# A change to a kernel

A Trainium2 kernel in raw Bass. Each change is traced through the code before it is run; then its result is given, and at the end why.

## The inputs

From the reference program:

~~~python
kernel_name = 'mk_flamingo_gated_d2_seqx_r8_7586e9'
~~~

The reference program's inputs, by name, type and shape:

~~~text
x: float32 [64, 64, 256]
ctx_512: float32 [64, 64, 64]
g_xattn: float32 [2]
g_ffn: float32 [2]
L0_ffn_gate_w: float32 [1024, 256]
L0_ffn_gate_b: float32 [1024]
L0_ffn_val_w: float32 [1024, 256]
L0_ffn_val_b: float32 [1024]
L0_ffn_out_w: float32 [256, 1024]
L0_ffn_out_b: float32 [256]
L1_xattn_Wq: float32 [2048, 256]
L1_xattn_w_kc_q: float32 [16, 128, 192]
L1_xattn_w_kc_kv: float32 [16, 128, 64]
L1_xattn_W_qr: float32 [16, 192, 64]
L1_xattn_W_kr: float32 [16, 64, 64]
L1_xattn_Wo: float32 [256, 2048]
L1_ffn_gate_w: float32 [8, 256]
L1_ffn_gate_b: float32 [8]
L1_ffn_bias: float32 [8]
L1_ffn_w1: float32 [8, 176, 256]
L1_ffn_b1: float32 [8, 176]
L1_ffn_w2: float32 [8, 256, 176]
L1_ffn_b2: float32 [8, 256]
~~~

## The kernel

This version passes the check below. Parts that the changes do not touch are left out, as marked.

~~~python
from contextlib import ExitStack
import numpy as np
import concourse.bass as bass
from concourse import mybir
ALU = mybir.AluOpType
ACT = mybir.ActivationFunctionType
AX = mybir.AxisListType
F32 = mybir.dt.float32
F16 = mybir.dt.float16
BF16 = mybir.dt.bfloat16
P = 128
BATCH, SEQ, D = 64, 64, 256
TILES = BATCH * SEQ // P
CD = 64
EPS = 1e-5
HID = 1024
# ... lines 17 to 21 left out
ROUND0 = 1536.0
MAGIC = float(2 ** 23 + 0x6600)
S_Q = 2.0 ** 6
S_X = 2.0 ** 8
# ... lines 26 to 51 left out
def build(nc, d, out, last_phase=4):
    with ExitStack() as ctx:
        def sb(name, shape, dt=F32):
            return ctx.enter_context(nc.sbuf_tensor(name, shape, dt))
        def sem(name):
            return ctx.enter_context(nc.semaphore(name))
        xs = sb("xs", [P, TILES, D])
# ... lines 59 to 61 left out
        gT = sb("gT", [P, 4])
        graw = sb("graw", [P, 4])
        g3s = sb("g3s", [P, 2])
# ... lines 65 to 70 stand in the diff
        lomask = sb("lomask", [P, 2, 8])
# ... lines 72 to 78 stand in the diff
        cosT = sb("cosT", [P, 2, SEQ])
        sinT = sb("sinT", [P, 2, SEQ])
# ... lines 81 to 89 left out
        gw16 = sb("gw16", [P, 2, 2, EXPERTS], F16)
        gb8 = sb("gb8", [P, 2, EXPERTS])
# ... lines 92 to 98 stand in the diff
            def __init__(self):
                self.at = 0
            def take(self, shape, dt=F32, rows=P):
# ... lines 102 to 109 left out
                if len(shape) > 1:
                    a = a.rearrange(f"p ({' '.join(names)}) -> p {' '.join(names)}",
# ... lines 112 to 144 stand in the diff
        sel3f = m0.take([EB, P], rows=24)
        selrf = m0.take([PAIRS1, P], rows=48)
# ... lines 147 to 156 left out
        m0c = Arena()
        m0c.at = m0d_at = max(m0.at, m0b.at)
        wraw = m0c.take([3, 8 * D])
        wabs = m0c.take([3, 1])
# ... lines 161 to 166 stand in the diff
        w2f = m0d.take([EB, D])
# ... lines 168 to 175 stand in the diff
        const_loads = [
            (graw[:, :], d["g"]), (idf[:, :], d["ident"]), (kvmask[:, :], d["kvmask"]), (rowhalf[:, :], d["rowhalf"]),
# ... lines 178 to 185 stand in the diff
        N_CONST = 16 * len(const_loads)
        N_X = 16 * 3
        m1 = Arena()
        ln1 = Norm(0, m1, S_Q)
        qA = m1.take([2, 2, 4, SEQ], F16)
        qB = m1.take([2, 2, 4, SEQ], F16)
        kA = m1.take([2, 2, 8, SEQ], F16)
# ... lines 193 to 224 stand in the diff
        kin = m3.take([2, 2, 2, SEQ])
# ... lines 226 to 248 left out
        D3 = 5
        m4 = Arena()
        ln4 = Norm(3, m4, S_X)
# ... lines 252 to 271 left out
        (e_tr, e_te, e_tl, e_hf, e_hh, e_sc, e_s1, e_rt, e_md, e_th, e_rk, e_cc, e_ct, e_cte, e_h, e_sl, e_cb2, e_hs, e_y, e_x, e_out) = (
             sem(f"e_{n}") for n in (
                 "tr", "te", "tl", "hf", "hh", "sc", "s1", "rt", "md", "th", "rk", "cc", "ct", "cte", "h", "sl", "cb2",
                 "hs", "y", "x", "out"))
        D4 = 5
# ... lines 277 to 279 left out
        def _(sp):
# ... lines 281 to 326 left out
            src = xs
# ... lines 328 to 336 left out
            sp.wait_ge(e_out, 16 * TILES)
        @block.gpsimd
        def _(g):
# ... lines 340 to 351 stand in the diff
                src = khT[:, bass.ts(t, 2), :]
                g.tensor_tensor(kA[:, p], src.unsqueeze(2).broadcast_to([P, 2, 8, SEQ]),
                                kvmask[:, :].unsqueeze(1).unsqueeze(3).broadcast_to([P, 2, 8, SEQ]), ALU.mult).then_inc(a_kx, 1)
                src = klT[:, bass.ts(t, 2), :]
                g.tensor_tensor(kB[:, p], src.unsqueeze(2).broadcast_to([P, 2, 8, SEQ]),
# ... lines 357 to 370 stand in the diff
                    return x.unsqueeze(2).broadcast_to([P, 2, 2, n])
                def table(x, n):
                    return x.unsqueeze(1).broadcast_to([P, 2, 2, n])
                def l_keys(t, p, used):
# ... lines 375 to 387 left out
                def l_values(t, p, used):
                    src = ctx2[:, bass.ts(t, 2), :]
# ... lines 390 to 401 left out
                    flat = vt1[:, p].rearrange("p b r n -> p b (r n)")
# ... lines 403 to 411 stand in the diff
            a.activation(gT[:, :], graw[:, :], ACT.Tanh).then_inc(tanh_done, 1)
            a.wait_ge(ld_kT, 32)
            a.activation(khT[:, :, :], kTf, ACT.Copy, scale=S_K).then_inc(k_hi, 1)
            for j in range(6):
                a.wait_ge(q_tr, j + 1)
                src = bank[j % 2][:, :].bitcast(BF16)
                if j < 4:
                    k, m = j // 2, j % 2
                    dst = wgv[:, m, k * HID:(k + 1) * HID]
                else:
                    m = j - 4
                    dst = wow[:, 4 * m:4 * m + 4, :]
# ... lines 424 to 441 left out
            def a_nmax(t, p, used):
                a.wait_ge(a_mt, t + 1)
                if used:
                    held(a, a_s, 4 * t - 4)
# ... lines 446 to 457 stand in the diff
                    held(a, a_s, 4 * t - 4)
                src = bank[0][0:64, :].rearrange("p (g b n) -> p g b n", g=4, b=2)
# ... lines 460 to 466 stand in the diff
                    a.wait_ge(f_tr, t + 1)
# ... lines 468 to 486 stand in the diff
                    a.wait_ge(l_tr, t + 1)
                    if used:
                        held(a, l_qa, 2 * t - 2)
                    a.activation(xT3[:, p, 0], bank[0][:, 0:2 * P].rearrange("p (c n) -> p c n", c=2), ACT.Copy).then_inc(l_te, 1)
                def l_qevac(j):
                    def f(t, p, used):
                        if used and j == 0:
                            held(a, l_s, 2 * t - 2)
                        a.wait_ge(l_qa, 2 * t + j + 1)
                        a.activation(qa[:, p, 0, 4 * j:4 * j + 4], bank[1][:, :].rearrange("p (c n) -> p c n", c=4),
                                     ACT.Copy, scale=S_L / (S_X * S_A)).then_inc(l_qe, 1)
                    return f
                def l_nmax(t, p, used):
# ... lines 500 to 516 left out
                def l_revac(b):
                    def f(t, p, used):
                        a.wait_ge(l_rb, 2 * t + b + 1)
                        if used:
                            held(a, l_c, 2 * t + b - 1)
                        elif t:
                            a.wait_ge(l_c, 2 * t + b - 1)
                        a.activation(rb3[:, b], bank[6][:, :], ACT.Copy).then_inc(l_re, 1)
                    return f
                def l_chigh(b):
                    def f(t, p, used):
                        if used and b == 0:
                            held(a, l_o, t - 1)
                        a.wait_ge(l_c, 2 * t + b + 1)
# ... lines 531 to 537 stand in the diff
                def e_tevac(t, p, used):
                    a.wait_ge(e_tr, t + 1)
# ... lines 540 to 542 left out
                def e_tanh(t, p, used):
# ... lines 544 to 547 left out
                def e_ctev(t, p, used):
# ... lines 549 to 553 left out
                def e_silu(c):
                    def f(t, p, used):
                        j0, j1 = CHUNKS4[c]
                        if used and c == 0:
                            held(a, e_hf, 3 * t - 3)
                        a.wait_ge(e_h, 3 * t + c + 1)
                        for j in range(j0, j1):
                            last = a.activation(sh4[:, p, j * P:(j + 1) * P], bank[3 + (p + c) % 2][:, (j - j0) * P:(j - j0 + 1) * P],
# ... lines 562 to 568 stand in the diff
            pe.wait_ge(consts_done, 1)
            pe.wait_ge(q_abs, 3)
            pe.matmul(bank[2][:, 0:3], ones_sum, wabs.rearrange("p a b -> p (a b)"), start=True, stop=True).then_inc(q_sum, 1)
            for j in range(6):
                if j >= 2:
                    pe.wait_ge(q_ev, j - 1)
                dst = bank[j % 2][:, :].bitcast(BF16)
# ... lines 576 to 627 left out
            def a_trans(t, p, used):
# ... lines 629 to 632 left out
                elif t:
                    pe.wait_ge(a_qe, 2 * t)
                    pe.wait_ge(a_ql, t)
                q = ln1.out[:, p, :].rearrange("n (g c) -> n g c", g=4)
# ... lines 637 to 646 stand in the diff
                    elif 4 * t + j >= 2:
# ... lines 648 to 653 stand in the diff
                    held(pe, a_nm, t)
                elif t:
                    pe.wait_ge(a_nm, t)
# ... lines 657 to 668 stand in the diff
                    elif 4 * t + j >= 2:
                        pe.wait_ge(a_exp, 4 * t + j - 1)
                    for c in range(2):
                        pair = 2 * (j % 2) + c
                        dst = bank[4 + j % 2][:, c * D:(c + 1) * D]
                        pe.matmul(dst, kA[:, p, b, 2 * pair:2 * pair + 2, :].rearrange("p k n -> p (k n)"),
                                  qA[:, p, b].rearrange("p g n -> p (g n)"), start=True, stop=False)
# ... lines 676 to 701 stand in the diff
                        pe.wait_ge(f_xe, t)
# ... lines 703 to 722 stand in the diff
                        held(pe, f_he, t)
                    elif t:
                        pe.wait_ge(f_he, t)
                    q = hm[:, p, :].bitcast(F16).rearrange("p (n two) -> p n two", two=2)[:, :, 0]
                    dst = bank[5][:, :].bitcast(F16)
                    for c in range(8):
                        last = pe.transpose(dst[:, c * P:(c + 1) * P], q[:, c * P:(c + 1) * P], id16[:, :])
                    last.then_inc(f_ht, 1)
# ... lines 731 to 743 stand in the diff
                    held(pe, ln3.xn, ln3.base + t + 1)
# ... lines 745 to 838 left out
                    def f(t, p, used):
                        if b == 0:
                            held(pe, l_vb, 2 * t + 2)
                        if used:
                            held(pe, l_c, 2 * t + b)
                        elif 2 * t + b:
                            pe.wait_ge(l_c, 2 * t + b)
                        for n, (vp, pp) in enumerate(((0, 0), (0, 1), (1, 0))):
                            last = pe.matmul(bank[5][:, :], vbd[:, p, vp, b], PT3[:, p, pp, b], start=(n == 0), stop=(n == 2))
                        last.then_inc(l_pv, 1)
# ... lines 849 to 938 left out
        def _(v):
# ... lines 940 to 980 left out
            v.scalar_tensor_tensor(w1T[:, 1], w1f, S_W1, w1T[:, 0], ALU.mult, ALU.subtract).then_inc(w_lo, 1)
# ... lines 982 to 1006 stand in the diff
                    held(v, a_s, 4 * t - 4)
                v.tensor_tensor(qA[64:128, p].rearrange("p b g n -> p g b n"),
# ... lines 1009 to 1024 stand in the diff
                def f_quant(t, p, used):
                    v.wait_ge(ln2.xn, ln2.base + t + 1)
                    v.tensor_reduce(gx[:, p, 0:1], ln2.out[:, p, :], AX.X, ALU.max, apply_absolute_value=True).then_inc(f_ab, 1)
                    v.wait_ge(f_ab, t + 1)
                    v.tensor_scalar(gx[:, p, 1:2], gx[:, p, 0:1], 1e-5, 1.0 / 127.0, ALU.max, ALU.mult).then_inc(f_c1, 1)
                    v.wait_ge(f_c1, t + 1)
                    v.reciprocal(gx[:, p, 2:3], gx[:, p, 1:2]).then_inc(f_c2, 1)
                    v.tensor_scalar(sg[:, p, :], gam[:, 0:2], gx[:, p, 1:2], None, ALU.mult).then_inc(f_sc, 1)
                    v.wait_ge(f_c2, t + 1)
# ... lines 1034 to 1070 stand in the diff
                for p in range(2):
                    v.memset(rr3[:, p], 0.0).then_inc(l_z, 1)
                v.wait_ge(l_z, 2)
                def l_max(j):
                    def f(t, p, used):
                        if used and j == 0:
                            held(v, l_mt, t - 1)
                        v.wait_ge(l_p1, 2 * t + j + 1)
                        v.tensor_reduce(mx3[:, p, 8 * j:8 * j + 8], bank[2][:, :].rearrange("p (k n) -> p k n", k=8),
                                        AX.X, ALU.max).then_inc(l_mx, 1)
                    return f
# ... lines 1082 to 1085 left out
                def l_qlow(j):
                    def f(t, p, used):
                        v.wait_ge(l_qe, 2 * t + j + 1)
                        v.scalar_tensor_tensor(qa[:, p, 1, 4 * j:4 * j + 4].rearrange("p k n -> p (k n)"), bank[1][:, :],
                                               S_L / (S_X * S_A), qa[:, p, 0, 4 * j:4 * j + 4].rearrange("p k n -> p (k n)"),
                                               ALU.mult, ALU.subtract).then_inc(l_ql, 1)
                    return f
                def l_plow(b):
                    def f(t, p, used):
                        v.wait_ge(l_ph, 2 * t + b + 1)
                        v.tensor_tensor(PT3[:, p, 1, b], PTf[:, b], PT3[:, p, 0, b], ALU.subtract).then_inc(l_pl, 1)
                    return f
# ... lines 1098 to 1107 left out
                    def f(t, p, used):
                        v.wait_ge(l_re, 2 * t + b + 1)
                        v.wait_ge(l_pv, 2 * t + b + 1)
                        v.scalar_tensor_tensor(cf[:, p, b], bank[5][:, :], S_C / (S_R * S_K), rb3[:, b],
                                               ALU.mult, ALU.mult).then_inc(l_c, 1)
                    return f
                def l_clow(b):
                    def f(t, p, used):
                        v.wait_ge(l_ch, 2 * t + b + 1)
                        half_b = slice(64 * b, 64 * b + 64)
                        v.tensor_tensor(cT[:, p, 1, :, half_b], cf[:, p, b].rearrange("p (k n) -> p k n", k=8),
                                        cT[:, p, 0, :, half_b], ALU.subtract).then_inc(l_cl, 1)
                    return f
# ... lines 1121 to 1128 stand in the diff
                v.wait_ge(l_x, TILES)
                def e_route(t, p, used):
# ... lines 1131 to 1172 left out
                def e_scale(c):
                    def f(t, p, used):
                        j0, j1 = CHUNKS4[c]
                        v.wait_ge(e_sl, 3 * t + c + 1)
                        v.wait_ge(e_cb2, 3 * t + c + 1)
                        v.scalar_tensor_tensor(hf[:, p, j0 * P:j1 * P], sh4[:, p, j0 * P:j1 * P], S_H, bank[5 + (p + c) % 2][:, 0:(j1 - j0) * P],
                                               ALU.mult, ALU.mult).then_inc(e_hf, 1)
                    return f
                def e_split(t, p, used):
# ... lines 1182 to 1185 left out
                    v.wait_ge(e_hh, t + 1)
                    v.tensor_tensor(hs[:, p, 1], hf[:, p], hs[:, p, 0], ALU.subtract).then_inc(e_hs, 1)
# ... lines 1188 to 1200 stand in the diff
    lomask[:64] = c["kvmask"][:64, None, :]
# ... lines 1202 to 1206 left out
    for pair in range(PAIRS1):
# ... lines 1208 to 1214 left out
    for pair in range(PAIRS1):
# ... lines 1216 to 1230 left out
def kernel(x, ctx_512, g_xattn, g_ffn, L0_ffn_gate_w, L0_ffn_gate_b, L0_ffn_val_w, L0_ffn_val_b, L0_ffn_out_w,
# ... lines 1232 to 1244 left out
        bg=np.asarray(L0_ffn_gate_b)[None, :], bv=np.asarray(L0_ffn_val_b)[None, :], bo=np.asarray(L0_ffn_out_b)[None, :],
# ... lines 1246 to 1259 left out
    out = nc.dram_tensor("out", (BATCH * SEQ, D), F32, kind="ExternalOutput").ap()
    build(nc, d, out, LAST_PHASE)
    got = run_bass_kernel_spmd(nc, [arrays], core_ids=[0])
    return got.results[0]["out"].reshape(BATCH, SEQ, D)
LAST_PHASE = 4
~~~

## The check

Each version is built for the chip and then run in the instruction-level simulator with its race detector on. The run must end, and the outputs must be finite and agree with the reference within bounds. A version can fail by a data race, a semaphore race, a deadlock, NaN or inf, wrong values, a read of memory that it has not written, or a refusal by the build. The simulator fills memory that was never written with NaN and refuses most reads of bytes that still belong to an earlier tile.

## Change 1, to the kernel above

~~~diff
--- before.py
+++ after.py
@@ -65,6 +65,7 @@
         idf = sb("idf", [P, P])
         id16 = sb("id16", [P, P], F16)
         idb = sb("idb", [P, P], BF16)
+        part = sb("part", [P, 2])
         half = sb("half", [P, 1])
         kvmask = sb("kvmask", [P, 8])
         rowhalf = sb("rowhalf", [P, 2])
@@ -72,7 +73,7 @@
         wgv = sb("wgv", [P, 2, 2 * HID], BF16)
         wow = sb("wow", [P, 8, D], BF16)
         gam = sb("gam", [P, 4])
-        bgv = sb("bgv", [P, 2, HID])
+        bgv = sb("bgv", [P, 2, HID], BF16)
         bo = sb("bo", [P, D])
         wA = sb("wA", [P, 2, 2, HEADS1 * CD], F16)
         wB = sb("wB", [P, 2, PAIRS1, D], F16)
@@ -92,7 +93,7 @@
         before = sb("before", [P, 8, 8])
         b2s = sb("b2s", [EXPERTS, D])
         sel3 = sb("sel3", [24, EB, P], BF16)
-        ARENA = 17 * 1024 + 256
+        ARENA = 18 * 1024
         arena = sb("arena", [P, ARENA])
         bank = [ctx.enter_context(nc.psum_tensor(f"bank{i}", [P, 512], F32)) for i in range(8)]
         class Arena:
@@ -112,33 +113,44 @@
                                     **dict(zip(names, shape)))
                 return a
         class Norm:
-            bn, agg, var, rstd, xn = (sem(f"ln_{n}") for n in ("bn", "agg", "var", "rstd", "xn"))
+            bn, agg, var, rstd, shift, xn = (sem(f"ln_{n}") for n in ("bn", "agg", "var", "rstd", "shift", "xn"))
             def __init__(self, ph, mem, scale):
                 self.scale = scale
                 self.base = ph * TILES
-                self.stat, self.mv, self.ve, self.rs = (
-                    mem.take([2, 6]), mem.take([2, 2]), mem.take([2, 1]), mem.take([2, 1]))
+                self.stat, self.mv, self.ve, self.rs, self.sh = (
+                    mem.take([2, 6]), mem.take([2, 2]), mem.take([2, 1]), mem.take([2, 1]), mem.take([2, 1]))
                 self.out = mem.take([2, D])
         passed = sem("passed")
         def held(eng, s, value):
             eng.wait_ge(s, value)
             eng.sem_inc(passed, 1)
-        def stats(v, ln, t, p):
+        def stats(v, ln, t, p, used):
+            if used:
+                v.wait_ge(ln.shift, ln.base + t - 1)
             v.bn_stats(ln.stat[:, p, :], xs[:, t, :]).then_inc(ln.bn, 1)
             held(v, ln.bn, ln.base + t + 1)
             v.bn_aggr(ln.mv[:, p, :], ln.stat[:, p, :]).then_inc(ln.agg, 1)
             v.wait_ge(ln.agg, ln.base + t + 1)
             v.tensor_scalar(ln.ve[:, p, :], ln.mv[:, p, 1:2], EPS, ln.scale ** -2, ALU.add, ALU.mult).then_inc(ln.var, 1)
-        def rstd(g, ln, t, p):
+        def rstd(g, ln, t, p, used):
             g.wait_ge(ln.var, ln.base + t + 1)
+            if used:
+                g.wait_ge(ln.xn, ln.base + t - 1)
             g.tensor_tensor(ln.rs[:, p, :], ln.ve[:, p, :], half[:, :], ALU.pow).then_inc(ln.rstd, 1)
-        def normalise(v, ln, t, p):
-            v.wait_ge(ln.rstd, ln.base + t + 1)
-            dst, src = ln.out[:, p, :], xs[:, t, :]
-            if ln is ln1:
-                dst = dst.rearrange("n (g k i) -> n k g i", k=8, g=4)
-                src = src.rearrange("n (k g i) -> n k g i", k=8, g=4)
-            v.tensor_scalar(dst, src, ln.mv[:, p, 0:1], ln.rs[:, p, :], ALU.subtract, ALU.mult).then_inc(ln.xn, 1)
+            held(g, ln.rstd, ln.base + t + 1)
+            g.tensor_scalar(ln.sh[:, p, :], ln.mv[:, p, 0:1], ln.rs[:, p, :], -1.0, ALU.mult, ALU.mult).then_inc(ln.shift, 1)
+        def normalise(ln, transposed):
+            def f(t, p, used):
+                a = nc.scalar
+                if used:
+                    held(a, transposed, t - 1)
+                a.wait_ge(ln.shift, ln.base + t + 1)
+                dst, src = ln.out[:, p, :], xs[:, t, :]
+                if ln is ln1:
+                    dst = dst.rearrange("n (g k i) -> n k g i", k=8, g=4)
+                    src = src.rearrange("n (k g i) -> n k g i", k=8, g=4)
+                a.activation(dst, src, ACT.Identity, scale=ln.rs[:, p, :], bias=ln.sh[:, p, :]).then_inc(ln.xn, 1)
+            return f
         m0 = Arena()
         kTf = m0.take([BATCH, SEQ])
         sel1f = m0.take([PAIRS1, P], rows=16)
@@ -161,6 +173,8 @@
         wqb = m0c.take([8 * D], BF16)
         rgam = m0c.take([4])
         ones_sum = m0c.take([P])
+        bgf = m0c.take([2, HID])
+        bgh = m0c.take([2, HID], BF16)
         m0d = Arena()
         m0d.at = m0d_at
         w1f = m0d.take([2, EXPERTS * EH])
@@ -168,8 +182,8 @@
         ld_const, ld_x, ld_kT, ld_w0, ld_w1 = (sem(n) for n in ("ld_const", "ld_x", "ld_kT", "ld_w0", "ld_w1"))
         consts_done, tanh_done, g_done = sem("consts_done"), sem("tanh_done"), sem("g_done")
         k_hi, k_lo, w_hi, w_lo, m_ah, m_bh = (sem(n) for n in ("k_hi", "k_lo", "w_hi", "w_lo", "m_ah", "m_bh"))
-        q_abs, q_sum, q_gam, q_rg, q_r1, q_r2, q_bf, q_tr, q_ev = (
-            sem(f"q_{n}") for n in ("abs", "sum", "gam", "rg", "r1", "r2", "bf", "tr", "ev"))
+        q_abs, q_sum, q_gam, q_rg, q_r1, q_r2, q_bf, q_tr, q_ev, q_bias = (
+            sem(f"q_{n}") for n in ("abs", "sum", "gam", "rg", "r1", "r2", "bf", "tr", "ev", "bias"))
         m_ld = [sem("m_ld0"), sem("m_ld1")]
         m_y, m_ye, m_z, m_ze, m_a, m_ae, m_b, m_be = (
             sem(f"m_{n}") for n in ("y", "ye", "z", "ze", "a", "ae", "b", "be"))
@@ -178,8 +192,8 @@
             (lomask[:, :, :], d["lomask"]), (sel1f, d["sel1"]), (sel3f, d["sel3"]), (selrf, d["selr"]), (cntf, d["cnt"]),
             (cosT[:, :, :], d["cosT"]), (sinT[:, :, :], d["sinT"]),
             (cosN[:, :, :], d["cosN"]), (sinN[:, :, :], d["sinN"]), (before[:, :, :], d["before"]),
-            (bo[:, :], d["bo"].broadcast_to([P, D])), (bgv[:, 0, :], d["bg"].broadcast_to([P, HID])),
-            (bgv[:, 1, :], d["bv"].broadcast_to([P, HID])),
+            (bo[:, :], d["bo"].broadcast_to([P, D])), (bgf[:, 0, :], d["bg"].broadcast_to([P, HID])),
+            (bgf[:, 1, :], d["bv"].broadcast_to([P, HID])), (part[:, :], d["part"]),
             (gb8[:, 0, :], d["gb"].broadcast_to([P, EXPERTS])), (gb8[:, 1, :], d["gbias"].broadcast_to([P, EXPERTS])),
             (b1c[:, :], d["b1"]), (b2s[:, :], d["b2"]), (gwT[:, :, :], d["gwT"]),
         ]
@@ -193,32 +207,35 @@
         kB = m1.take([2, 2, 8, SEQ], F16)
         mx1 = m1.take([2, 2, 16])
         PT1 = m1.take([2, 4, 512])
-        vx = m1.take([2, 8, 18])
+        vx = m1.take([2, 8, 32])
+        oT1 = m1.take([2, 4, P])
         rec1 = m1.take([2, 32, 1])
         att1 = m1.take([2, 32, 8])
-        (a_qt, a_qe, a_ql, a_kx, a_kb, a_p1, a_mx, a_mt, a_nm, a_s, a_exp, a_vx, a_pv, a_rec, a_att,
+        (a_qt, a_qe, a_ql, a_kx, a_kb, a_p1, a_mx, a_mt, a_nm, a_s, a_exp, a_vx, a_pv, a_oe, a_o, a_rec, a_att,
          a_x, a_vz) = (sem(f"a_{n}") for n in (
-             "qt", "qe", "ql", "kx", "kb", "p1", "mx", "mt", "nm", "s", "exp", "vx", "pv", "rec", "att",
+             "qt", "qe", "ql", "kx", "kb", "p1", "mx", "mt", "nm", "s", "exp", "vx", "pv", "oe", "o", "rec", "att",
              "x", "vz"))
-        D1 = 4
+        D1 = 5
         m2 = Arena()
         ln2 = Norm(1, m2, 1.0)
         gx = m2.take([2, 4])
         sg = m2.take([2, 2])
         xm = m2.take([2, D])
         xqT = m2.take([2, 2, P], BF16)
-        gate = m2.take([2, HID])
+        rpart = m2.take([2, 6], BF16)
+        rres = m2.take([2, 2])
+        rqT = m2.take([2, P], BF16, rows=6)
         val = m2.take([2, HID])
         sil = m2.take([2, HID])
         hm = m2.take([2, HID])
         gh = m2.take([2, 4])
         hqT = m2.take([2, 8, P], BF16)
-        yb = m2.take([2, D])
-        (f_ab, f_c1, f_c2, f_c3, f_sc, f_xm, f_tr, f_xe, f_gp, f_vp, f_g, f_v, f_sil, f_h, f_ha, f_h1, f_h2,
-         f_hm, f_ht, f_he, f_o, f_y, f_x) = (sem(f"f_{n}") for n in (
-             "ab", "c1", "c2", "c3", "sc", "xm", "tr", "xe", "gp", "vp", "g", "v", "sil", "h", "ha", "h1",
-             "h2", "hm", "ht", "he", "o", "y", "x"))
-        D2 = 4
+        xb = m2.take([2, D])
+        (f_ab, f_c1, f_c2, f_c3, f_sc, f_xm, f_rq, f_tr, f_xe, f_gp, f_vp, f_sil, f_h, f_ha, f_h1, f_h2,
+         f_hm, f_ht, f_he, f_o, f_xb, f_x) = (sem(f"f_{n}") for n in (
+             "ab", "c1", "c2", "c3", "sc", "xm", "rq", "tr", "xe", "gp", "vp", "sil", "h", "ha", "h1",
+             "h2", "hm", "ht", "he", "o", "xb", "x"))
+        D2 = 5
         m3 = Arena()
         ln3 = Norm(2, m3, S_X)
         xT3 = m3.take([2, 2, 2, P], F16)
@@ -340,12 +357,28 @@
             g.wait_ge(ld_const, N_CONST)
             g.wait_ge(ld_x, N_X)
             g.wait_ge(consts_done, 1)
+            g.wait_ge(q_rg, 1)
+            for k in range(2):
+                g.tensor_scalar(bgf[:, k], bgf[:, k], rgam[:, k:k + 1], None, ALU.mult).then_inc(q_bias, 1)
+            for n in range(2):
+                g.wait_ge(q_bias, 2 + 3 * n)
+                g.tensor_copy(bgh, bgf).then_inc(q_bias, 1)
+                g.wait_ge(q_bias, 3 + 3 * n)
+                g.tensor_scalar(bgh, bgh, part[:, n:n + 1], None, ALU.mult).then_inc(q_bias, 1)
+                g.wait_ge(q_bias, 4 + 3 * n)
+                g.tensor_tensor(bgf, bgf, bgh, ALU.add).then_inc(q_bias, 1)
+            g.wait_ge(q_bias, 8)
+            g.tensor_copy(bgv[:, :, :], bgf).then_inc(q_bias, 1)
             g.wait_ge(m_be, PAIRS1)
             g.wait_ge(m_ae, PAIRS1)
             g.wait_ge(w_lo, 2)
             for p in range(2):
+                g.memset(vx[:, p], 0.0).then_inc(a_vz, 1)
+            g.wait_ge(a_vz, 2)
+            for p in range(2):
                 g.tensor_copy(vx[:, p].rearrange("t n (k i) -> t n k i", k=2)[:, :, :, 8],
-                              rowhalf[:, :].unsqueeze(1).broadcast_to([P, 8, 2]))
+                              rowhalf[:, :].unsqueeze(1).broadcast_to([P, 8, 2])).then_inc(a_vz, 1)
+            g.wait_ge(a_vz, 4)
             def a_keys(t, p, used):
                 if used:
                     g.wait_ge(a_s, 4 * t - 4)
@@ -357,14 +390,33 @@
                                 lomask[:, :, :].unsqueeze(3).broadcast_to([P, 2, 8, SEQ]), ALU.mult).then_inc(a_kb, 1)
             def a_values(t, p, used):
                 if used:
-                    held(g, a_pv, t - 1)
+                    held(g, a_pv, 4 * t - 4)
                 g.tensor_tensor(vx[:, p].rearrange("t n (k i) -> t n k i", k=2)[:, :, :, 0:8],
                                 ctx2[:, bass.ts(t, 2), :].rearrange("t b (n k i) -> t (b n) k i", n=4, k=2),
                                 rowhalf[:, :].unsqueeze(1).unsqueeze(3).broadcast_to([P, 8, 2, 8]),
                                 ALU.mult).then_inc(a_vx, 1)
-            tiles_loop(g, D1, [(0, lambda t, p, u: rstd(g, ln1, t, p)), (1, a_keys), (2, a_values)])
+            tiles_loop(g, D1, [(0, lambda t, p, u: rstd(g, ln1, t, p, u)), (3, a_values), (1, a_keys)])
             if last_phase >= 2:
-                tiles_loop(g, D2, [(0, lambda t, p, u: rstd(g, ln2, t, p))])
+                g.wait_ge(a_x, TILES)
+                def f_rparts(t, p, used):
+                    r = gx[:, p, 2:3]
+                    held(g, f_c2, t + 1)
+                    if used:
+                        held(g, f_tr, t - 1)
+                    g.tensor_copy(rpart[:, p, 0:3], r.broadcast_to([P, 3])).then_inc(f_rq, 1)
+                    g.wait_ge(f_rq, 5 * t + 1)
+                    g.tensor_tensor(rres[:, p, 0:1], r, rpart[:, p, 0:1], ALU.subtract).then_inc(f_rq, 1)
+                    held(g, f_rq, 5 * t + 2)
+                    g.tensor_copy(rpart[:, p, 3:5], rres[:, p, 0:1].broadcast_to([P, 2])).then_inc(f_rq, 1)
+                    g.wait_ge(f_rq, 5 * t + 3)
+                    g.tensor_tensor(rres[:, p, 1:2], rres[:, p, 0:1], rpart[:, p, 3:4], ALU.subtract).then_inc(f_rq, 1)
+                    held(g, f_rq, 5 * t + 4)
+                    g.tensor_copy(rpart[:, p, 5:6], rres[:, p, 1:2]).then_inc(f_rq, 1)
+                def f_xbias(t, p, used):
+                    if used:
+                        g.wait_ge(f_x, t - 1)
+                    g.tensor_tensor(xb[:, p], xs[:, t, :], bo[:, :], ALU.add).then_inc(f_xb, 1)
+                tiles_loop(g, D2, [(2, f_rparts), (0, lambda t, p, u: rstd(g, ln2, t, p, u)), (4, f_xbias)])
             if last_phase >= 3:
                 g.wait_ge(f_x, TILES)
                 def twice(x, n):
@@ -403,9 +455,9 @@
                     g.tensor_copy(vbd[:, p, 0], flat).then_inc(l_vb, 1)
                     g.wait_ge(l_vb, 2 * t + 1)
                     g.tensor_tensor(vbd[:, p, 1], flat, vbd[:, p, 0], ALU.subtract).then_inc(l_vb, 1)
-                tiles_loop(g, D3, [(0, lambda t, p, u: rstd(g, ln3, t, p)), (3, l_values), (1, l_keys)])
+                tiles_loop(g, D3, [(0, lambda t, p, u: rstd(g, ln3, t, p, u)), (3, l_values), (1, l_keys)])
             if last_phase >= 4:
-                tiles_loop(g, D4, [(0, lambda t, p, u: rstd(g, ln4, t, p))])
+                tiles_loop(g, D4, [(0, lambda t, p, u: rstd(g, ln4, t, p, u))])
         @block.scalar
         def _(a):
             a.wait_ge(ld_const, N_CONST)
@@ -446,12 +498,18 @@
                 a.activation(qB[64:80, p].rearrange("p b g n -> p b (g n)"),
                              bank[3][0:16, 0:2 * P].unsqueeze(1).broadcast_to([16, 2, 2 * P]),
                              ACT.Copy, scale=-1.0 / (S_Q * S_K)).then_inc(a_nm, 1)
-            def a_exps(t, p, used):
-                if used:
-                    held(a, a_pv, t - 1)
-                for j in range(4):
+            def a_exps(j):
+                def f(t, p, used):
+                    if used and j == 0:
+                        held(a, a_pv, 4 * t - 4)
                     a.wait_ge(a_s, 4 * t + j + 1)
                     a.activation(PT1[:, p, j], bank[4 + j % 2][:, :], ACT.Exp, scale=8.0 ** -0.5 / (S_Q * S_K)).then_inc(a_exp, 1)
+                return f
+            def a_oevac(t, p, used):
+                a.wait_ge(a_pv, 4 * t + 4)
+                if used:
+                    held(a, a_o, t - 1)
+                a.activation(oT1[:, p].rearrange("p g n -> p (g n)"), bank[6][:, :], ACT.Copy).then_inc(a_oe, 1)
             def a_qevac(t, p, used):
                 a.wait_ge(a_qt, t + 1)
                 if used:
@@ -460,7 +518,8 @@
                 a.activation(qA[0:64, p].rearrange("p b g n -> p g b n"), src, ACT.Copy).then_inc(a_qe, 1)
                 a.wait_ge(a_qe, 2 * t + 1)
                 a.activation(qB[0:64, p], qA[0:64, p], ACT.Copy).then_inc(a_qe, 1)
-            tiles_loop(a, D1, [(3, a_nmax), (3, a_exps), (1, a_qevac)])
+            tiles_loop(a, D1, [(2, a_qevac), (3, a_nmax), (3, a_exps(0)), (3, a_exps(1)), (4, a_oevac), (1, normalise(ln1, a_qt)),
+                               (3, a_exps(2)), (3, a_exps(3))])
             if last_phase >= 2:
                 a.wait_ge(a_x, TILES)
                 def f_xevac(t, p, used):
@@ -468,19 +527,22 @@
                     if used:
                         held(a, f_vp, 2 * t - 2)
                     a.activation(xqT[:, p], bank[0][:, 0:P].bitcast(F16).rearrange("p (c n) -> p c n", c=2),
-                                 ACT.Copy, bias=-ROUND0).then_inc(f_xe, 1)
-                def f_silu(t, p, used):
-                    a.wait_ge(f_g, 2 * t + 2)
-                    if used:
-                        held(a, f_h, t - 1)
-                    a.activation(sil[:, p], gate[:, p], ACT.Silu).then_inc(f_sil, 1)
+                                 ACT.Copy, bias=-ROUND0)
+                    a.activation(rqT[:, p], bank[7][0:6, 0:P // 2].bitcast(BF16), ACT.Copy).then_inc(f_xe, 1)
+                def f_silu(j):
+                    def f(t, p, used):
+                        if used and j == 0:
+                            held(a, f_h, 2 * t - 2)
+                        a.wait_ge(f_gp, 2 * t + j + 1)
+                        a.activation(sil[:, p, j * 512:(j + 1) * 512], bank[1 + j][:, :], ACT.Silu, scale=sg[:, p, 0:1]).then_inc(f_sil, 1)
+                    return f
                 def f_hevac(t, p, used):
                     a.wait_ge(f_ht, t + 1)
                     if used:
                         held(a, f_o, t - 1)
                     a.activation(hqT[:, p], bank[5][:, :].bitcast(F16).rearrange("p (c n) -> p c n", c=8),
                                  ACT.Copy, bias=-ROUND0).then_inc(f_he, 1)
-                tiles_loop(a, D2, [(3, f_hevac), (2, f_silu), (1, f_xevac)])
+                tiles_loop(a, D2, [(3, f_silu(0)), (3, f_silu(1)), (4, f_hevac), (1, normalise(ln2, f_tr)), (2, f_xevac)])
             if last_phase >= 3:
                 a.wait_ge(f_x, TILES)
                 def l_tevac(t, p, used):
@@ -531,7 +593,7 @@
                         a.activation(cT[:, p, 0, :, 64 * b:64 * b + 64], cf[:, p, b].rearrange("p (k n) -> p k n", k=8),
                                      ACT.Copy).then_inc(l_ch, 1)
                     return f
-                tiles_loop(a, D3, [(2, l_qevac(0)), (3, l_nmax), (3, l_exps(0)), (4, l_revac(0)), (4, l_revac(1)),
+                tiles_loop(a, D3, [(2, l_qevac(0)), (3, l_nmax), (1, normalise(ln3, l_tr)), (3, l_exps(0)), (4, l_revac(0)), (4, l_revac(1)),
                                    (1, l_tevac), (4, l_chigh(0)), (2, l_qevac(1)), (3, l_exps(1)), (4, l_chigh(1))])
             if last_phase >= 4:
                 a.wait_ge(l_x, TILES)
@@ -562,7 +624,7 @@
                                                 ACT.Silu, bias=b1c[:, j:j + 1], scale=1.0 / (S_X * S_W1))
                         last.then_inc(e_sl, 1)
                     return f
-                tiles_loop(a, D4, [(2, e_tevac), (3, e_silu(0)), (3, e_ctev), (3, e_silu(1)), (3, e_silu(2)), (2, e_tanh)])
+                tiles_loop(a, D4, [(2, e_tevac), (3, e_silu(0)), (1, normalise(ln4, e_tr)), (3, e_ctev), (3, e_silu(1)), (3, e_silu(2)), (2, e_tanh)])
         @block.tensor
         def _(pe):
             pe.wait_ge(ld_const, N_CONST)
@@ -637,10 +699,11 @@
                 for g in range(4):
                     last = pe.transpose(bank[0][0:64, g * P:(g + 1) * P], q[:, g], idf[:, :])
                 last.then_inc(a_qt, 1)
-            def a_pass1(t, p, used):
-                held(pe, a_qe, 2 * t + 1)
-                held(pe, a_kx, t + 1)
-                for j in range(4):
+            def a_pass1(j):
+                def f(t, p, used):
+                    if j == 0:
+                        held(pe, a_qe, 2 * t + 1)
+                        held(pe, a_kx, t + 1)
                     b, gp = j // 2, j % 2
                     if used:
                         held(pe, a_mx, 4 * t + j - 1)
@@ -648,6 +711,7 @@
                         pe.wait_ge(a_mx, 4 * t + j - 1)
                     pe.matmul(bank[1 + j % 2][:, :], qA[0:64, p, b, 2 * gp:2 * gp + 2, :].rearrange("p g n -> p (g n)"),
                               kA[0:64, p, b].rearrange("p k n -> p (k n)"), start=True, stop=True).then_inc(a_p1, 1)
+                return f
             def a_maxT(t, p, used):
                 held(pe, a_mx, 4 * t + 4)
                 if used:
@@ -657,12 +721,13 @@
                 for gp in range(2):
                     last = pe.transpose(bank[3][0:16, gp * P:(gp + 1) * P], mx1[:, p, gp, :], idf[:, :])
                 last.then_inc(a_mt, 1)
-            def a_scores(t, p, used):
-                held(pe, a_nm, t + 1)
-                held(pe, a_ql, t + 1)
-                held(pe, a_qe, 2 * t + 2)
-                held(pe, a_kb, t + 1)
-                for j in range(4):
+            def a_scores(j):
+                def f(t, p, used):
+                    if j == 0:
+                        held(pe, a_nm, t + 1)
+                        held(pe, a_ql, t + 1)
+                        held(pe, a_qe, 2 * t + 2)
+                        held(pe, a_kb, t + 1)
                     b = j // 2
                     if used:
                         held(pe, a_exp, 4 * t + j - 1)
@@ -676,26 +741,41 @@
                         last = pe.matmul(dst, kB[0:80, p, b, 2 * pair:2 * pair + 2, :].rearrange("p k n -> p (k n)"),
                                          qB[0:80, p, b].rearrange("p g n -> p (g n)"), start=False, stop=True)
                     last.then_inc(a_s, 1)
-            def a_sums(t, p, used):
-                held(pe, a_exp, 4 * t + 4)
-                held(pe, a_vx, t + 1)
+                return f
+            def a_weighted(j):
+                def f(t, p, used):
+                    if j == 0:
+                        held(pe, a_exp, 4 * t + 4)
+                        held(pe, a_vx, t + 1)
+                        if used:
+                            held(pe, a_oe, t)
+                        elif t:
+                            pe.wait_ge(a_oe, t)
+                    b = j // 2
+                    for c in range(2):
+                        pair = 2 * (j % 2) + c
+                        dst = bank[6][32 * pair:32 * pair + 32, :].rearrange("p (g b n) -> p g b n", g=4, b=2)
+                        last = pe.matmul(dst[:, :, b], vx[:, p, 4 * b + pair, :],
+                                         PT1[:, p, j, c * D:(c + 1) * D].rearrange("p (g n) -> p g n", g=4), start=True, stop=True)
+                    last.then_inc(a_pv, 1)
+                return f
+            def a_outT(t, p, used):
+                held(pe, a_oe, t + 1)
                 if used:
                     held(pe, a_att, t)
                 elif t:
                     pe.wait_ge(a_att, t)
-                for b in range(2):
-                    dst = bank[6][64 * b:64 * b + 64, 0:288].rearrange("p (n k g i) -> p n g k i", n=4, k=2, g=4)
-                    for pair in range(4):
-                        for g in range(4):
-                            col = (pair % 2) * D + g * 64
-                            last = pe.matmul(dst[:, pair, g], PT1[:, p, 2 * b + pair // 2, col:col + 64],
-                                             vx[:, p, 4 * b + pair, :].rearrange("p (k i) -> p k i", k=2), start=True, stop=True)
-                last.then_inc(a_pv, 1)
-            tiles_loop(pe, D1, [(3, a_maxT), (4, a_sums), (3, a_scores), (2, a_pass1), (1, a_trans)])
+                for g in range(4):
+                    last = pe.transpose(bank[7][:, g * P:(g + 1) * P], oT1[:, p, g], idf[:, :])
+                last.then_inc(a_o, 1)
+            tiles_loop(pe, D1, [(2, a_trans), (4, a_weighted(0)), (3, a_maxT), (4, a_weighted(1)), (4, a_weighted(2)),
+                                (3, a_scores(0)), (3, a_scores(1)), (4, a_weighted(3)), (3, a_scores(2)), (3, a_scores(3)),
+                                (2, a_pass1(0)), (2, a_pass1(1)), (4, a_outT), (2, a_pass1(2)), (2, a_pass1(3))])
             if last_phase >= 2:
                 pe.wait_ge(a_x, TILES)
                 def f_trans(t, p, used):
                     held(pe, f_xm, t + 1)
+                    held(pe, f_rq, 5 * t + 5)
                     if used:
                         held(pe, f_xe, t)
                     elif t:
@@ -703,20 +783,23 @@
                     q = xm[:, p, :].bitcast(F16).rearrange("p (n two) -> p n two", two=2)[:, :, 0]
                     dst = bank[0][:, 0:P].bitcast(F16)
                     for c in range(2):
-                        last = pe.transpose(dst[:, c * P:(c + 1) * P], q[:, c * P:(c + 1) * P], id16[:, :])
-                    last.then_inc(f_tr, 1)
-                def f_prod(t, p, used):
-                    held(pe, f_xe, t + 1)
-                    for j in range(4):
-                        done, made = (f_g, f_gp) if j < 2 else (f_v, f_vp)
+                        pe.transpose(dst[:, c * P:(c + 1) * P], q[:, c * P:(c + 1) * P], id16[:, :])
+                    pe.transpose(bank[7][0:6, 0:P // 2].bitcast(BF16), rpart[:, p, :], idb[:, :]).then_inc(f_tr, 1)
+                def f_prod(k, j):
+                    made, done = ((f_gp, f_sil), (f_vp, f_h))[k]
+                    def f(t, p, used):
+                        if k == 0 and j == 0:
+                            held(pe, f_xe, t + 1)
                         if used:
-                            held(pe, done, 2 * t)
+                            held(pe, done, 2 * t + j - 1)
                         elif t:
-                            pe.wait_ge(done, 2 * t)
+                            pe.wait_ge(done, 2 * t + j - 1)
+                        dst = bank[1 + 2 * k + j][:, :]
+                        cols = slice(k * HID + j * 512, k * HID + (j + 1) * 512)
                         for c in range(2):
-                            last = pe.matmul(bank[1 + j][:, :], xqT[:, p, c, :], wgv[:, c, j * 512:(j + 1) * 512],
-                                             start=(c == 0), stop=(c == 1))
-                        last.then_inc(made, 1)
+                            pe.matmul(dst, xqT[:, p, c, :], wgv[:, c, cols], start=(c == 0), stop=False)
+                        pe.matmul(dst, rqT[:, p], bgv[0:6, k, j * 512:(j + 1) * 512], start=False, stop=True).then_inc(made, 1)
+                    return f
                 def f_htrans(t, p, used):
                     held(pe, f_hm, t + 1)
                     if used:
@@ -731,13 +814,15 @@
                 def f_outp(t, p, used):
                     held(pe, f_he, t + 1)
                     if used:
-                        held(pe, f_y, t)
+                        held(pe, f_x, t)
                     elif t:
-                        pe.wait_ge(f_y, t)
+                        pe.wait_ge(f_x, t)
                     for c in range(8):
                         last = pe.matmul(bank[6][:, 0:D], hqT[:, p, c, :], wow[:, c, :], start=(c == 0), stop=(c == 7))
                     last.then_inc(f_o, 1)
-                tiles_loop(pe, D2, [(4, f_outp), (3, f_htrans), (2, f_prod), (1, f_trans)])
+                pe.wait_ge(q_bias, 9)
+                tiles_loop(pe, D2, [(3, f_prod(0, 0)), (3, f_prod(0, 1)), (4, f_htrans), (3, f_prod(1, 0)), (3, f_prod(1, 1)),
+                                    (2, f_trans), (4, f_outp)])
             if last_phase >= 3:
                 pe.wait_ge(f_x, TILES)
                 def l_trans(t, p, used):
@@ -982,25 +1067,22 @@
             v.scalar_tensor_tensor(w2T[:, 1], w2f, S_W2, w2T[:, 0], ALU.mult, ALU.subtract).then_inc(w_lo, 1)
             v.wait_ge(ld_x, N_X)
             v.wait_ge(tanh_done, 1)
+            v.tensor_scalar(gam[:, 3:4], gam[:, 2:3], gT[:, 2:3], None, ALU.mult)
+            v.tensor_scalar(bo[:, :], bo[:, :], gT[:, 2:3], None, ALU.mult)
             v.tensor_scalar(g3s[:, 0:1], gT[:, 1:2], 1.0 / (S_C * S_B), None, ALU.mult).then_inc(g_done, 1)
             v.tensor_scalar(g3s[:, 1:2], gT[:, 3:4], 1.0 / (S_H * S_W2), None, ALU.mult).then_inc(g_done, 1)
             v.wait_ge(m_ae, PAIRS1)
             v.wait_ge(m_be, PAIRS1)
             v.wait_ge(w_lo, 2)
-            def norm_of(ln, guard):
+            def a_max(j):
                 def f(t, p, used):
-                    if used:
-                        guard(t)
-                    normalise(v, ln, t, p)
-                return f
-            def a_max(t, p, used):
-                if used:
-                    held(v, a_mt, t - 1)
-                for j in range(4):
+                    if used and j == 0:
+                        held(v, a_mt, t - 1)
                     b, gp = j // 2, j % 2
                     v.wait_ge(a_p1, 4 * t + j + 1)
                     v.tensor_reduce(mx1[:, p, gp, 8 * b:8 * b + 8], bank[1 + j % 2][:, :].rearrange("p (k n) -> p k n", k=8),
                                     AX.X, ALU.max).then_inc(a_mx, 1)
+                return f
             def a_qlow(t, p, used):
                 v.wait_ge(a_qe, 2 * t + 1)
                 if used:
@@ -1009,16 +1091,18 @@
                                 bank[0][0:64, :].rearrange("p (g b n) -> p g b n", g=4, b=2),
                                 qA[0:64, p].rearrange("p b g n -> p g b n"), ALU.subtract).then_inc(a_ql, 1)
             def a_final(t, p, used):
-                o = bank[6][:, 0:288].rearrange("p (h i) -> p h i", h=32)
-                v.wait_ge(a_pv, t + 1)
-                v.reciprocal(rec1[:, p], o[:, :, 8:9]).then_inc(a_rec, 1)
+                o = bank[7][:, :].rearrange("p (g k i) -> p g k i", g=4, k=8)
+                rec = rec1[:, p].rearrange("p (g k) o -> p g k o", g=4)
+                v.wait_ge(a_o, t + 1)
+                v.reciprocal(rec, o[:, :, :, 8:9]).then_inc(a_rec, 1)
                 v.wait_ge(a_rec, t + 1)
-                v.tensor_tensor(att1[:, p], o[:, :, 0:8], rec1[:, p].broadcast_to([P, 32, 8]), ALU.mult).then_inc(a_att, 1)
+                att = att1[:, p].rearrange("p (k g) i -> p g k i", g=4)
+                v.tensor_tensor(att, o[:, :, :, 0:8], rec.broadcast_to([P, 4, 8, 8]), ALU.mult).then_inc(a_att, 1)
                 v.wait_ge(a_att, t + 1)
                 v.scalar_tensor_tensor(xs[:, t, :], att1[:, p].rearrange("p h i -> p (h i)"), gT[:, 0:1], xs[:, t, :],
                                        ALU.mult, ALU.add).then_inc(a_x, 1)
-            tiles_loop(v, D1, [(4, a_final), (0, lambda t, p, u: stats(v, ln1, t, p)),
-                               (1, norm_of(ln1, lambda t: held(v, a_qt, t - 1))), (2, a_max), (1, a_qlow)])
+            tiles_loop(v, D1, [(5, a_final), (2, a_qlow), (0, lambda t, p, u: stats(v, ln1, t, p, u)),
+                               (2, a_max(0)), (2, a_max(1)), (2, a_max(2)), (2, a_max(3))])
             if last_phase >= 2:
                 v.wait_ge(a_x, TILES)
                 v.wait_ge(q_ev, 6)
@@ -1034,37 +1118,30 @@
                     if used:
                         held(v, f_tr, t - 1)
                     v.tensor_scalar(xm[:, p, :], ln2.out[:, p, :], gx[:, p, 2:3], MAGIC, ALU.mult, ALU.add).then_inc(f_xm, 1)
-                def f_gv(t, p, used):
-                    if used:
-                        held(v, f_sil, t - 1)
-                    v.wait_ge(f_sc, t + 1)
-                    for k, (made, done, dst) in enumerate(((f_gp, f_g, gate), (f_vp, f_v, val))):
-                        for j in range(2):
-                            v.wait_ge(made, 2 * t + j + 1)
-                            v.scalar_tensor_tensor(dst[:, p, j * 512:(j + 1) * 512], bank[1 + 2 * k + j][:, :], sg[:, p, k:k + 1],
-                                                   bgv[:, k, j * 512:(j + 1) * 512], ALU.mult, ALU.add).then_inc(done, 1)
                 def f_hidden(t, p, used):
-                    v.wait_ge(f_sil, t + 1)
-                    v.wait_ge(f_v, 2 * t + 2)
-                    v.tensor_tensor(val[:, p], sil[:, p], val[:, p], ALU.mult).then_inc(f_h, 1)
-                    v.wait_ge(f_h, t + 1)
+                    for j in range(2):
+                        part_j = slice(j * 512, (j + 1) * 512)
+                        v.wait_ge(f_sil, 2 * t + j + 1)
+                        v.wait_ge(f_vp, 2 * t + j + 1)
+                        v.scalar_tensor_tensor(val[:, p, part_j], bank[3 + j][:, :], sg[:, p, 1:2], sil[:, p, part_j],
+                                               ALU.mult, ALU.mult).then_inc(f_h, 1)
+                    v.wait_ge(f_h, 2 * t + 2)
                     v.tensor_reduce(gh[:, p, 0:1], val[:, p], AX.X, ALU.max, apply_absolute_value=True).then_inc(f_ha, 1)
                     v.wait_ge(f_ha, t + 1)
                     v.tensor_scalar(gh[:, p, 1:2], gh[:, p, 0:1], 1e-5, 1.0 / 127.0, ALU.max, ALU.mult).then_inc(f_h1, 1)
                     v.wait_ge(f_h1, t + 1)
                     v.reciprocal(gh[:, p, 2:3], gh[:, p, 1:2]).then_inc(f_h2, 1)
-                    v.tensor_scalar(gh[:, p, 3:4], gh[:, p, 1:2], gam[:, 2:3], None, ALU.mult).then_inc(f_c3, 1)
+                    v.tensor_scalar(gh[:, p, 3:4], gh[:, p, 1:2], gam[:, 3:4], None, ALU.mult).then_inc(f_c3, 1)
                     v.wait_ge(f_h2, t + 1)
                     if used:
                         held(v, f_ht, t - 1)
                     v.tensor_scalar(hm[:, p], val[:, p], gh[:, p, 2:3], MAGIC, ALU.mult, ALU.add).then_inc(f_hm, 1)
                 def f_final(t, p, used):
                     v.wait_ge(f_o, t + 1)
-                    v.scalar_tensor_tensor(yb[:, p], bank[6][:, 0:D], gh[:, p, 3:4], bo[:, :], ALU.mult, ALU.add).then_inc(f_y, 1)
-                    v.wait_ge(f_y, t + 1)
-                    v.scalar_tensor_tensor(xs[:, t, :], yb[:, p], gT[:, 2:3], xs[:, t, :], ALU.mult, ALU.add).then_inc(f_x, 1)
-                tiles_loop(v, D2, [(4, f_final), (2, f_gv), (0, lambda t, p, u: stats(v, ln2, t, p)),
-                                   (1, norm_of(ln2, lambda t: None)), (1, f_quant), (2, f_hidden)])
+                    v.wait_ge(f_xb, t + 1)
+                    v.wait_ge(f_c3, t + 1)
+                    v.scalar_tensor_tensor(xs[:, t, :], bank[6][:, 0:D], gh[:, p, 3:4], xb[:, p], ALU.mult, ALU.add).then_inc(f_x, 1)
+                tiles_loop(v, D2, [(5, f_final), (2, f_quant), (0, lambda t, p, u: stats(v, ln2, t, p, u)), (3, f_hidden)])
             if last_phase >= 3:
                 v.wait_ge(f_x, TILES)
                 v.wait_ge(g_done, 4)
@@ -1121,8 +1198,8 @@
                 def l_final(t, p, used):
                     v.wait_ge(l_o, t + 1)
                     v.scalar_tensor_tensor(xs[:, t, :], bank[7][:, 0:D], g3s[:, 0:1], xs[:, t, :], ALU.mult, ALU.add).then_inc(l_x, 1)
-                tiles_loop(v, D3, [(2, l_qlow(0)), (4, l_rsum), (0, lambda t, p, u: stats(v, ln3, t, p)),
-                                   (1, norm_of(ln3, lambda t: held(v, l_tr, t - 1))), (2, l_max(0)), (3, l_plow(0)),
+                tiles_loop(v, D3, [(2, l_qlow(0)), (4, l_rsum), (0, lambda t, p, u: stats(v, ln3, t, p, u)),
+                                   (2, l_max(0)), (3, l_plow(0)),
                                    (5, l_final), (4, l_context(0)), (1, l_tlow), (4, l_clow(0)),
                                    (2, l_qlow(1)), (4, l_context(1)), (2, l_max(1)), (3, l_plow(1)), (4, l_clow(1))])
             if last_phase >= 4:
@@ -1188,13 +1265,15 @@
                 def e_final(t, p, used):
                     v.wait_ge(e_y, t + 1)
                     v.scalar_tensor_tensor(xs[:, t, :], bank[7][:, 0:D], g3s[:, 1:2], xs[:, t, :], ALU.mult, ALU.add).then_inc(e_x, 1)
-                tiles_loop(v, D4, [(5, e_final), (3, e_comb), (0, lambda t, p, u: stats(v, ln4, t, p)),
-                                   (1, norm_of(ln4, lambda t: held(v, e_tr, t - 1))), (2, e_tlow), (3, e_scale(0)), (3, e_scale(1)),
+                tiles_loop(v, D4, [(5, e_final), (3, e_comb), (0, lambda t, p, u: stats(v, ln4, t, p, u)),
+                                   (2, e_tlow), (3, e_scale(0)), (3, e_scale(1)),
                                    (2, e_route), (3, e_scale(2)), (3, e_split)])
 def constants():
     c = {}
     c["ident"] = np.eye(P, dtype=np.float32)
     r = np.arange(P)
+    c["part"] = np.zeros((P, 2), np.float32)
+    c["part"][:6] = [[0, 0], [-1, 0], [-1, -1], [0, 0], [-1, 0], [0, 0]]
     c["kvmask"] = ((r[:, None] % 64) // 8 == np.arange(8)[None, :]).astype(np.float32)
     c["rowhalf"] = (r[:, None] // 64 == np.arange(2)[None, :]).astype(np.float32)
     lomask = np.zeros((P, 2, 8), np.float32)
~~~

### Trace

**Step 1. Inventory in diff order.**
- New `part`; `bgv` becomes BF16; the arena grows to 18432 floats.
- `Norm` gains `shift` and `sh`. `stats` and `rstd` gain guards, and normalising moves to ScalarE.
- `bgf` and `bgh` join `m0c`; new `q_bias`; the bias loads go to `bgf`.
- `m1`: `vx` 18→32, `oT1`, semaphores `a_oe`, `a_o`, D1=5. `m2`: `rpart`, `rres`, `rqT`, `xb`; `gate` and `yb` go; D2=5.
- GpSimd: bias split, `vx` zeroing, `f_rparts`, `f_xbias`, new order.
- ScalarE: `a_exps(j)`, `a_oevac`, `f_silu(j)`, rewritten `f_xevac`.
- PE: per-j functions, `a_weighted` (bank 6), `a_outT` (bank 7), bias matmul.
- VectorE: `gam[:,3:4]`, scaled `bo`, `a_final` on bank 7, fused `f_hidden`/`f_final`; `f_gv` goes. Phases 3 and 4 lose their VectorE normalise. `c["part"]` is added.

**Step 2. Arena overlap.** `bgf` sits behind `wraw` (6144 floats) in `m0c`, while `m0d` starts at the same `m0d_at`. Does `w1f` plus `w2f` reach `bgf`? With EB blocks of 128 hidden columns they take about 512·EB floats. Three chunks, each within one bank of four blocks, bound EB by 12, so at most 6144, short of `bgf`. Phase 1 has 534+1024+2048+64+4096+512+1024+64+512 = 9878 floats. `bgf` starts above 4096 (`kTf`) + 1024 + 6144 = 11264, so phase 1 does not touch it. Lines 147 to 156 are left out, so the `m0c` total cannot be formed.

**Step 3. Bias split.** `q_bias` is 2 after two scalings. n=0 waits 2, 3, 4 and leaves 5; n=1 waits 5, 6, 7 and leaves 8; the last copy waits 8 and makes 9, which PE awaits. Every read of `bgf` or `bgh` therefore follows a completed write. Rows 0..5 of `part` leave hi, mid, lo, hi, mid, hi. `rpart` holds r_hi three times, r_mid twice, r_lo once. The product is r·b/gam to about three bf16 parts, and `sg` = gam·gx1 restores b. The increment behind `q_rg` is in left-out lines.

**Step 4. Norm.** `rs*x + sh`, with `sh = mv*rs*-1`, equals the old expression. For t=2, `stats` waits `shift ≥ base+1`: tile 0's reads of `ve` and `mv` are finished. `rstd` waits `xn ≥ base+1`, so tile 0's normalise has read `rs` and `sh`. `held(g, ln.rstd, …)` orders `rs` before its own read on GpSimd.

**Step 5. Phase 1 indices.** `a_pv` now counts four per tile; reuse for t=2 waits 4t−4 = 4, tile 0 complete. Pair 3 writes partitions 96..127 of bank 6 with M=32, K=128, and b chooses columns. Each matmul has `start=True`. The Trainium skill says this clears written bits over the bank and quadrant, not data, so b=1 leaves b=0's results intact. Columns 9..15 of each 16 are zeros from `g.memset(vx[:, p], 0.0)`, ordered by `a_vz ≥ 2`; the ones column is awaited at 4. After the transpose, bank 7 is (g, kv, i), and `att` writes head kv·4+g, matching the removed `p n g k i` placement.

**Step 6. Phase 1 deadlock?** At step s:
- PE: trans(s−2), W0(s−4), maxT(s−3), W1, W2, S0, S1(s−3), W3, S2, S3, P0, P1(s−2), outT(s−4), P2, P3.
- ScalarE: qevac(s−2), nmax, exp0, exp1(s−3), oevac(s−4), norm(s−1), exp2, exp3.

oevac needs W3, which stands behind S1; S1 needs nmax(s−3), earlier on ScalarE. S2 needs exp0, before oevac. outT needs oevac and `a_att ≥ s−4`, from VectorE's first entry final(s−5), whose outT ran in step s−1. P2 needs max0(s−2), behind stats(s), which needs only shift(s−2). GpSimd's keys(s−1) waits scores(s−3), but values(s−3) comes first and the scores use older keys. At s=0 only stats and rstd run; the last VectorE step, s=TILES+4, runs final(TILES−1) alone. The cycle question is answered no.

**Step 7. Bank guards, phase 1.** Bank 6: W0(t) waits `a_oe ≥ t`. `oT1`: oevac waits `a_o ≥ t−1`. Bank 7: outT waits `a_att ≥ t`, which comes after both VectorE reads. No pair is left unordered.

**Step 8. Phase 2 counts.** prod(0,j) at t=1 waits `f_sil ≥ 1+j`, exactly silu(j) of tile 0; prod(1,j) does likewise on `f_h`. `xqT` and `rqT` reuse waits `f_vp ≥ 2t−2`. `f_trans` waits `f_rq ≥ 5t+5`, five increments per tile. Bank 7 [0:6, 0:64] as bf16 is [6,128], matching `rqT[:, p]`. The bias matmul has K=6 on both operands. `f_final` waits `f_xb` and `f_c3`; `xb` reuse waits `f_x ≥ t−1`.

**Step 9. The removed `f_sc` wait.** Removing `f_gv` removes `v.wait_ge(f_sc, t + 1)`, yet ScalarE reads `sg[:, p, 0:1]`. Does anything order it? `sg` is issued before `xm` on VectorE; `xm` raises `f_xm`, then `f_tr`, `f_xe`, `f_gp` lead to the silu. The Trainium skill calls the VectorE queue strict FIFO, and says the next op starts after the pipe empties, but warns that this is no visibility fence for an immediately following dependent op. Here there is an intervening `v.wait_ge(f_c2, t + 1)`, a whole `xm` op with its completion increment, and three engines between. The unsignalled `bo` and `gam[:,3:4]` writes have many awaited VectorE ops behind them before `f_xbias` or `f_hidden`. An order through later completion covers these, with a small remaining doubt for `sg`.

**Step 10. Overwrites of `sg` and `gx`.** quant(2) at step 4 rewrites slot 0. hidden(0) at step 3 already waited `f_sil ≥ 2`, so both silu reads are done; that value also implies `f_tr ≥ 1` and `f_rq ≥ 5`, so `f_rparts(0)` has read `gx[2:3]`. The silu and `f_rparts` reads are closed by `v.wait_ge(f_sil, 2 * t + j + 1)`, VectorE's own read of `sg[:, p, 1:2]` by `v.wait_ge(f_h, 2 * t + 2)`.

**Step 11. Phase 2 cycle?** rparts(s−2) needs quant(s−2), which needs norm(s−2) from step s−1. htrans(s−4) needs hidden from s−1. outp needs hevac(s−4) and final(s−5). trans(s−2) needs rparts of this step, which precedes rstd(s). All point backwards.

**Step 12. Phases 3 and 4.** norm(s−1) on ScalarE precedes `l_tevac` of that tile, but stands behind `l_nmax(s−3)`. The PE order there is left out, so a cycle can be neither shown nor excluded. Phase 4 puts `e_tevac` two steps back, leaving norm a step of slack.

**Step 13. Operand rules.** GpSimd touches only SBUF. `f_hidden` and `f_final` take one PSUM input each. `f_final`'s algebra, gh·gam·gT plus x + gT·bo, equals the old pair of ops.

**Step 14. Forecast.** No printed line yields a fault. The riskiest access is ScalarE's read of `sg`, covered by the `f_xm`→`f_tr`→`f_xe`→`f_gp` chain behind it on VectorE; next is the unseen PE order in phase 3. The version should pass.

Verdict before the run: it passes the check (chance of passing: 80 in 100).

### Result

The version passed the check.

## Why change 1 passed

A near version was refused by the build:

~~~text
ValueError: I-259: Engine Pool is invalid for TensorScalarPtr instruction. Must be DVE. A scalar_tensor_tensor runs only on the Vector engine (DVE), and the compiler refuses the program. Use nc.vector.scalar_tensor_tensor
  line 1338, in kernel: build(nc, d, out, LAST_PHASE)
  line 355, in build: @block.gpsimd
  line 367, in _: g.scalar_tensor_tensor(bgf, bgh, part[:, n:n + 1], bgf, ALU.mult, ALU.add).then_inc(q_bias, 1)
~~~

From that version to this one:

~~~diff
--- before.py
+++ after.py
@@ -362,9 +362,11 @@
                 g.tensor_scalar(bgf[:, k], bgf[:, k], rgam[:, k:k + 1], None, ALU.mult).then_inc(q_bias, 1)
             for n in range(2):
-                g.wait_ge(q_bias, 2 + 2 * n)
+                g.wait_ge(q_bias, 2 + 3 * n)
                 g.tensor_copy(bgh, bgf).then_inc(q_bias, 1)
-                g.wait_ge(q_bias, 3 + 2 * n)
-                g.scalar_tensor_tensor(bgf, bgh, part[:, n:n + 1], bgf, ALU.mult, ALU.add).then_inc(q_bias, 1)
-            g.wait_ge(q_bias, 6)
+                g.wait_ge(q_bias, 3 + 3 * n)
+                g.tensor_scalar(bgh, bgh, part[:, n:n + 1], None, ALU.mult).then_inc(q_bias, 1)
+                g.wait_ge(q_bias, 4 + 3 * n)
+                g.tensor_tensor(bgf, bgf, bgh, ALU.add).then_inc(q_bias, 1)
+            g.wait_ge(q_bias, 8)
             g.tensor_copy(bgv[:, :, :], bgf).then_inc(q_bias, 1)
             g.wait_ge(m_be, PAIRS1)
@@ -819,5 +821,5 @@
                         last = pe.matmul(bank[6][:, 0:D], hqT[:, p, c, :], wow[:, c, :], start=(c == 0), stop=(c == 7))
                     last.then_inc(f_o, 1)
-                pe.wait_ge(q_bias, 7)
+                pe.wait_ge(q_bias, 9)
                 tiles_loop(pe, D2, [(3, f_prod(0, 0)), (3, f_prod(0, 1)), (4, f_htrans), (3, f_prod(1, 0)), (3, f_prod(1, 1)),
                                     (2, f_trans), (4, f_outp)])
@@ -1339,3 +1341,3 @@
     got = run_bass_kernel_spmd(nc, [arrays], core_ids=[0])
     return got.results[0]["out"].reshape(BATCH, SEQ, D)
-LAST_PHASE = 1
+LAST_PHASE = 4
~~~

The near version broke in the bf16 bias split on GpSimd. The near version did it with `g.scalar_tensor_tensor(bgf, bgh, part[:, n:n + 1], bgf, ALU.mult, ALU.add)`. The build refused it: "Engine Pool is invalid for TensorScalarPtr instruction. Must be DVE". That rule comes from the message.

The passing version writes the product with `g.tensor_scalar(bgh, bgh, part[:, n:n + 1], None, ALU.mult)` and adds with `g.tensor_tensor(bgf, bgf, bgh, ALU.add)`. Both were accepted on GpSimd.

Each round now makes three increments, not two, so the thresholds on GpSimd had to follow. Two scalings give 2. Round 0 waits for 2, 3, 4 and ends at 5; round 1 waits for 5, 6, 7 and ends at 8. `g.wait_ge(q_bias, 8)` guards the copy to `bgv`, which makes 9, the value in `pe.wait_ge(q_bias, 9)`. Had PE kept 7, that wait alone would not have covered the copy to `bgv` (not run).

The waits between these GpSimd operations follow the code's own producer-consumer order. Elsewhere, the printed guards `held(a, a_o, t - 1)`, `held(pe, a_oe, t)` and `held(pe, a_att, t)` order reuse of `oT1`, bank 6 and bank 7. The simulator pass settles nothing about the chip.

The trace in hindsight. The forecast was right. Step 3 decided the counts: 2, 5, 8 and 9 recount correctly. Step 13, "GpSimd touches only SBUF", is true but left unasked whether each instruction may run on GpSimd, the point on which the near version fell.

Step 9 is false in "three engines between": the chain from `xm` to the silu runs through PE, ScalarE and PE, so two engines. Its order still holds.

Step 2 rested on left-out lines and an inferred EB; its 9878 floats for phase 1 recount correctly. Step 12 left the PE order of phase 3 open; the result shows no deadlock there in the simulator. Step 9's doubt about `sg` raised no race in the simulator; on a chip it is not run.

To carry over. When an operation on GpSimd is replaced or added, check that the instruction itself is allowed on that engine, and when one instruction becomes two, recount every wait on its semaphore, including the one on another engine.
